# A change to a kernel

A Trainium2 kernel in raw Bass. Each change is traced through the code before it is run; then its result is given, and at the end why.

## The inputs

From the reference program:

~~~python
kernel_name = 'mk_sandwich_d1_jaxref_r8_2dea79'
~~~

The reference program's inputs, by name, type and shape:

~~~text
L0_attn_x: float32 [8, 256, 128]
L0_attn_Wk: float32 [128, 128]
L0_attn_bk: float32 [128]
L0_attn_Wq: float32 [128, 128]
L0_attn_bq: float32 [128]
L0_attn_Wv: float32 [128, 128]
L0_attn_bv: float32 [128]
L0_attn_Wlr: float32 [128, 1]
L0_attn_blr: float32 [1]
L0_attn_W1: float32 [128, 128]
L0_attn_b1: float32 [128]
L0_attn_W2: float32 [128, 128]
L0_attn_b2: float32 [128]
L0_ffn_ln_g: float32 [128]
L0_ffn_ln_b: float32 [128]
L0_ffn_rW: float32 [128, 8]
L0_ffn_rb: float32 [8]
L0_ffn_W1: float32 [8, 128, 256]
L0_ffn_b1: float32 [8, 256]
L0_ffn_W2: float32 [8, 256, 128]
L0_ffn_b2: float32 [8, 128]
~~~

## The kernel

This version passes the check below. Parts that the changes do not touch are left out, as marked.

~~~python
from contextlib import ExitStack
import concourse.bass as bass
from concourse import mybir
ALU = mybir.AluOpType
ACT = mybir.ActivationFunctionType
AX_X = mybir.AxisListType.X
F32 = mybir.dt.float32
F32R = mybir.dt.float32r
ENG = mybir.EngineType
P = 128
BLOCK = 512
LN_EPS = 1e-5
LR = 0.01
WD = 0.01
MAX_ALR = 0.1
ADAM_EPS = 1e-8
def widths(D, E, HF):
    packs = []
    for names in ((("Wk", D), ("Wv", D), ("W1", D), ("Wlr", D), ("blr", 1), ("vectors", 7 + E * HF // D)),
                  (("W2", D), ("W2T", D), ("Wq", D), ("rW", E), ("rb", E), ("b2", D))):
        pack, first = {}, 0
        for name, width in names:
            pack[name] = (first, width)
            first += width
        packs.append((pack, first))
    return packs
def memory_and_experts(nc, x, early, late, fW1, fW2, out):
    B, S, D = x.shape
    E, H, HF = fW1.shape
    N = B * S
    T = N // P
    NB = N // BLOCK
    TB = BLOCK // P
    C = HF // P
    assert D == P and H == P and T == NB * TB
    UNITS = NB * E * C
    UB = E * C
    PIECES = 4
    GRAD_SCALE = 2.0 * MAX_ALR / D
    x_v = x.rearrange("b s d -> (b s) d").rearrange("(p t) d -> p t d", p=P)
    out_v = out.rearrange("b s d -> (b s) d").rearrange("(p t) d -> p t d", p=P)
    with ExitStack() as ctx:
        def sb(name, shape, dt=F32):
            return ctx.enter_context(nc.sbuf_tensor(name, shape, dt))
        def sem(name):
            return ctx.enter_context(nc.semaphore(name))
        bank = [ctx.enter_context(nc.psum_tensor(f"bank{i}", [P, BLOCK], F32)) for i in range(8)]
# ... lines 48 to 83 left out
        RING, SPLIT_RING = 6, 5
# ... lines 85 to 89 left out
        lo_buf = [sb(f"lo_buf{i}", [P, BLOCK], F32R) for i in range(SPLIT_RING)]
        ident = sb("ident", [P, P])
        (early_at, early_width), (late_at, late_width) = widths(D, E, HF)
        early_sb = sb("early_sb", [P, early_width])
        late_sb = sb("late_sb", [P, late_width])
        def part(pack, at, name):
            first, width = at[name]
            return pack[:, first:first + width]
        wk_sb, wv_sb, w1_sb, wlr_b, blr_b, cols = (part(early_sb, early_at, n) for n in early_at)
        w2_sb, w2T_sb, wq_sb, rw_sb, rb_b, b2_stack = (part(late_sb, late_at, n) for n in late_at)
        BK, BQ, BV, B1, B2, G, BB, FB1 = range(8)
        w1n, w2n = sb("w1n", [P, P]), sb("w2n", [P, P])
        adam_tmp = sb("adam_tmp", [P, 2, P])
        gb = sb("gb", [P, 2, NB])
        gbs = sb("gbs", [P, 2])
        gb_tmp = sb("gb_tmp", [P, 2])
        bn = sb("bn", [P, 2])
        b2_hi = sb("b2_hi", [P, H], F32R)
        b2_lo = sb("b2_lo", [P, H], F32R)
# ... lines 109 to 114 left out
        minus_half = sb("minus_half", [P, TB])
        ramp = sb("ramp", [P, TB, E])
        lg, ex, pr, eq, oh1, oh2 = (kT[:, i * T * E:(i + 1) * T * E].rearrange("p (t e) -> p t e", e=E)
                                    for i in range(6))
        w_hi = sb("w_hi", [P, T, E], F32R)
        red = kT[:, 6 * T * E:7 * T * E].rearrange("p (i t) -> p i t", t=T)
        x_in = [sem(f"x_in{i}") for i in range(NB)]
        early_in, late_in, fw1_in, fw2_in = (sem(n) for n in ("early_in", "late_in", "fw1_in", "fw2_in"))
        out_done = sem("out_done")
        zeroed, ident_ready, half_ready, table_ready, ramp_ready, wpad_zero = (sem(n) for n in (
            "zeroed", "ident_ready", "half_ready", "table_ready", "ramp_ready", "wpad_zero"))
        sel_ready, fw_hi_done, fw_lo_done, b2hi_done, b2lo_done = (sem(n) for n in (
            "sel_ready", "fw_hi_done", "fw_lo_done", "b2hi_done", "b2lo_done"))
        dve_step = sem("dve_step")
        vpe_ready = [sem(f"vpe_ready{i}") for i in range(5)]
        rstd_ready = [sem(f"rstd_ready{i}") for i in range(5)]
        xn_ready, k_mm, kT_ready, v_mm, vT_ready, z1_mm, sig1_ready = (sem(n) for n in (
            "xn_ready", "k_mm", "kT_ready", "v_mm", "vT_ready", "z1_mm", "sig1_ready"))
        s1_done, h1_done, hv_done, alr_mm, alr_ready, z2_mm, sig2_ready, s2_done = (sem(n) for n in (
            "s1_done", "h1_done", "hv_done", "alr_mm", "alr_ready", "z2_mm", "sig2_ready", "s2_done"))
        e_done, u2_done, d2_done, dz2_done, dh1_mm, dh1_done, u1_done, d1_done, dz1_done = (
            sem(n) for n in ("e_done", "u2_done", "d2_done", "dz2_done", "dh1_mm", "dh1_done",
                             "u1_done", "d1_done", "dz1_done"))
        tr_mm, tr_out, q_mm, qT_ready, gw2_mm, gw1_mm, w2n_ready, w1n_ready, bn_ready = (
            sem(n) for n in ("tr_mm", "tr_out", "q_mm", "qT_ready", "gw2_mm", "gw1_mm",
                             "w2n_ready", "w1n_ready", "bn_ready"))
        rz1_mm, rsig1_ready, rh1_done, rz2_mm, rsig2_ready, r_done, r_tr = (sem(n) for n in (
            "rz1_mm", "rsig1_ready", "rh1_done", "rz2_mm", "rsig2_ready", "r_done", "r_tr"))
        x1_ready, zt_ready, zt_tr, zT_ready, zhi_done, zlo_done = (
            sem(n) for n in ("x1_ready", "zt_ready", "zt_tr",
                             "zT_ready", "zhi_done", "zlo_done"))
        lg_mm, lg_shift, ex_ready, w_ready, w_tr, wT_ready = (sem(n) for n in (
            "lg_mm", "lg_shift", "ex_ready", "w_ready", "w_tr", "wT_ready"))
        rs1_done, rs2_done, shift_ready, lg_read, dp_done = (sem(n) for n in (
            "rs1_done", "rs2_done", "shift_ready", "lg_read", "dp_done"))
        h_mm, g_done, wb_mm, t_done, hi_done, lo_done, y_mm = (sem(n) for n in (
            "h_mm", "g_done", "wb_mm", "t_done", "hi_done", "lo_done", "y_mm"))
        oT_ready, o_tr, y_ready, yn_done = (sem(n) for n in (
            "oT_ready", "o_tr", "y_ready", "yn_done"))
        TURNS = [("x", 0), ("x", 1), ("x", 2)]
        for w in range(NB + 1):
            TURNS += [turn for turn in (("dz2", w - 1), ("k", w), ("h1", w), ("dz1", w - 1), ("x", w + 3))
                      if 0 <= turn[1] < NB]
        def turn(kind, b):
            return TURNS.index((kind, b))
        WARM_UP = 24
        Y_TR, Y_STATS, Y_NORM = 1, 2, 5
        ROUTER, ROUTER_STEPS, EXP, EXP_PIECES, W_TR = 0, 3, 1, 6, 11
        R_TR, NORM_R, RESIDUAL, NORM_Z, Z_TR, Z_LOW = 3, 5, 8, 11, 13, 14
        RZ1, RZ2 = (0, 1, 2, 0), (3, 5, 6, 1)
        R_BANK = (4, 5, 4, 4)
        H_AHEAD, WB_AHEAD, T_AHEAD, HI_AHEAD, LO_AHEAD = 5, 4, 3, 3, 2
        def tiles(b):
            return range(TB * b, TB * b + TB)
        def cut(tensor, b):
            return tensor[:, b * BLOCK:(b + 1) * BLOCK]
        def tok(tensor, b):
            return tensor[:, TB * b:TB * b + TB, :]
        def col(i):
            return cols[:, i:i + 1]
        def bank3(i):
            return bank[i][:].rearrange("p (t d) -> p t d", d=P)
        block = ctx.enter_context(nc.Block())
        @block.sync
        def _(sp):
            def load_x(b):
                sp.dma_start(tok(x_tok, b), tok(x_v, b)).then_inc(x_in[b], 16)
            load_x(0)
            sp.dma_start(early_sb[:], early).then_inc(early_in, 16)
            load_x(1)
            load_x(2)
            sp.dma_start(late_sb[:], late).then_inc(late_in, 16)
            load_x(3)
            sp.dma_start(fW_raw[:].rearrange("p (e f) -> p e f", f=HF),
                         fW1.rearrange("e h f -> h e f")).then_inc(fw1_in, 16)
            sp.wait_ge(fw_lo_done, PIECES)
            sp.dma_start(fW_raw[:].rearrange("p (e h) -> p e h", h=H),
                         fW2.rearrange("e (c f) h -> f (e c) h", f=P)).then_inc(fw2_in, 16)
            for b in range(NB):
                sp.wait_ge(yn_done, b + 1)
                sp.dma_start(tok(out_v, b), tok(x1_tok, b)).then_inc(out_done, 16)
            sp.wait_ge(out_done, 16 * NB)
        @block.gpsimd
        def _(pool):
            pool.memset(ident[:], 0.0).then_inc(zeroed, 1)
            pool.wait_ge(zeroed, 1)
            pool.affine_select(out=ident[:], in_=ident[:], compare_op=ALU.not_equal, fill=1.0, base=0,
                               pattern=[[-1, P]], channel_multiplier=1).then_inc(ident_ready, 1)
            pool.memset(minus_half[:], -0.5).then_inc(half_ready, 1)
            pool.wait_ge(half_ready, 1)
            def rsqrt(ln, b):
                pool.wait_ge(vpe_ready[ln], b + 1)
                pool.tensor_tensor(rstd[:, ln, TB * b:TB * b + TB], vpe[:, ln, TB * b:TB * b + TB],
                                   minus_half[:], ALU.pow).then_inc(rstd_ready[ln], 1)
            rsqrt(LX, 0)
            rsqrt(LX, 1)
# ... lines 211 to 214 left out
            def split_weights(layer, piece, loaded, hi, lo):
                if piece == 0:
                    pool.wait_ge(loaded, 16)
                s = slice(piece * E * HF // PIECES, (piece + 1) * E * HF // PIECES)
                pool.tensor_scalar(hi[:, s], fW_raw[:, s], 1.0, 0.0, ALU.mult, ALU.add).then_inc(fw_hi_done, 1)
                pool.wait_ge(fw_hi_done, layer * PIECES + piece + 1)
                pool.tensor_tensor(lo[:, s], fW_raw[:, s], hi[:, s].bitcast(F32),
                                   ALU.subtract).then_inc(fw_lo_done, 1)
# ... lines 223 to 236 left out
            pool.wait_ge(ident_ready, 1)
            pool.tensor_tensor(sel[:], ident[:, 0:E], ident[:, E:2 * E], ALU.add).then_inc(sel_ready, 1)
            pool.wait_ge(late_in, 16)
            pool.tensor_scalar(b2_hi[:], b2_stack, 1.0, 0.0, ALU.mult, ALU.add).then_inc(b2hi_done, 1)
# ... lines 241 to 243 left out
            def clear_w(b):
                pool.wait_ge(rh1_done, b + 1)
                pool.memset(w_pad[:, TB * b:TB * b + TB, :], 0.0).then_inc(wpad_zero, 1)
# ... lines 247 to 256 left out
            def lo(n):
                pool.wait_ge(hi_done, n + 1)
                pool.tensor_tensor(lo_buf[n % SPLIT_RING][:], t_buf[n % RING], hi_buf[n % SPLIT_RING][:].bitcast(F32),
                                   ALU.subtract).then_inc(lo_done, 1)
# ... lines 261 to 277 left out
        def _(pe):
            def mm(out_, lhsT, rhs, start=True, stop=True):
                return pe.matmul(out_, lhsT, rhs, start=start, stop=stop)
            def transposed(kind, b, pieces):
                n = turn(kind, b)
                if n:
                    pe.wait_ge(tr_out, n)
                for i in range(TB):
                    last = pe.transpose(bank[7][:, i * P:(i + 1) * P], pieces(i), ident[:])
                last.then_inc(tr_mm, 1)
            def feature_major_x(b):
                pe.wait_ge(xn_ready, b + 1)
                transposed("x", b, lambda i: xn_tok[:, TB * b + i, :])
            def token_major(kind, source, b, ready):
                pe.wait_ge(ready, b + 1)
                transposed(kind, b, lambda i: source[:, b * BLOCK + i * P:b * BLOCK + (i + 1) * P])
            def k_product(b):
                pe.wait_ge(tr_out, turn("x", b) + 1)
                if b:
                    pe.wait_ge(kT_ready, b)
                mm(bank[1][:], wk_sb, cut(xnT, b)).then_inc(k_mm, 1)
            def q_product(b):
                pe.wait_ge(late_in, 16)
                if b:
                    pe.wait_ge(qT_ready, b)
                else:
                    pe.wait_ge(kT_ready, NB)
                mm(bank[1][:], wq_sb, cut(xnT, b)).then_inc(q_mm, 1)
            def v_product(b):
                if b:
                    pe.wait_ge(alr_ready, b)
                mm(bank[2][:], wv_sb, cut(xnT, b)).then_inc(v_mm, 1)
            def alr_product(b):
                pe.wait_ge(vT_ready, b + 1)
                mm(bank[2][:], wlr_b, cut(xnT, b)).then_inc(alr_mm, 1)
            def z1_product(b):
                pe.wait_ge(kT_ready, b + 1)
                if b:
                    pe.wait_ge(sig1_ready, b)
                    pe.wait_ge(s1_done, b)
                mm(bank[3][:], w1_sb, cut(kT, b)).then_inc(z1_mm, 1)
            def z2_product(b):
                pe.wait_ge(h1_done, b + 1)
                if b == 0:
                    pe.wait_ge(late_in, 16)
                else:
                    pe.wait_ge(sig2_ready, b)
                    pe.wait_ge(s2_done, b)
                mm(bank[5][:], w2_sb, cut(h1T, b)).then_inc(z2_mm, 1)
            def dh1_product(b):
                pe.wait_ge(dz2_done, b + 1)
                if b:
                    pe.wait_ge(dh1_done, b)
                mm(bank[6][:], w2T_sb, cut(dz2T, b)).then_inc(dh1_mm, 1)
            def gradient(into, left, right, b, kind, done):
                pe.wait_ge(tr_out, turn(kind, b) + 1)
                for t in tiles(b):
                    last = mm(into, left[:, t, :], right[:, t, :], start=(t == 0), stop=(t == T - 1))
                if b == NB - 1:
                    last.then_inc(done, 1)
            def keep_clock(count):
                for _ in range(count):
                    pe.transpose(bank[6][:, 0:P], ident[:], ident[:])
            pe.wait_ge(ident_ready, 1)
            keep_clock(WARM_UP)
            feature_major_x(0)
            pe.wait_ge(early_in, 16)
            k_product(0)
            feature_major_x(1)
            v_product(0)
            z1_product(0)
            k_product(1)
            alr_product(0)
            feature_major_x(2)
            for w in range(NB + 1):
                if w:
                    dh1_product(w - 1)
                    token_major("dz2", dz2T, w - 1, dz2_done)
                if w < NB:
                    z2_product(w)
                if w + 1 < NB:
                    v_product(w + 1)
                if w < NB:
                    token_major("k", kT, w, kT_ready)
                if w == NB:
                    q_product(w - 1)
                if w:
                    gradient(bank[0][:, 0:P], h1_tok, dz2_tok, w - 1, "dz2", gw2_mm)
                if w + 1 < NB:
                    z1_product(w + 1)
                if w < NB:
                    token_major("h1", h1T, w, h1_done)
                if w + 1 < NB:
                    alr_product(w + 1)
                if w:
                    token_major("dz1", dz1T, w - 1, dz1_done)
                if w + 2 < NB:
                    k_product(w + 2)
                if w + 3 < NB:
                    feature_major_x(w + 3)
                if 0 < w < NB:
                    q_product(w - 1)
                if w:
                    gradient(bank[4][:, 0:P], k_tok, dz1_tok, w - 1, "dz1", gw1_mm)
            def rz1_product(b):
                if b == 0:
                    pe.wait_ge(w1n_ready, 1)
                    pe.wait_ge(qT_ready, NB)
                if b == NB - 1:
                    pe.wait_ge(rs1_done, 1)
                mm(bank[RZ1[b]][:], w1n[:], cut(qT, b)).then_inc(rz1_mm, 1)
            def rz2_product(b):
                pe.wait_ge(rh1_done, b + 1)
                if b == 0:
                    pe.wait_ge(w2n_ready, 1)
                    pe.wait_ge(dh1_done, NB)
                if b == NB - 1:
                    pe.wait_ge(rs1_done, 2)
                mm(bank[RZ2[b]][:], w2n[:], cut(r_h1T, b)).then_inc(rz2_mm, 1)
            def r_transpose(b):
                pe.wait_ge(r_done, b + 1)
                if b == 1:
                    pe.wait_ge(rs2_done, 2)
                if b >= 2:
                    pe.wait_ge(lg_read, b)
                for i in range(TB):
                    last = pe.transpose(bank[R_BANK[b]][:, i * P:(i + 1) * P],
                                        rT[:, b * BLOCK + i * P:b * BLOCK + (i + 1) * P], ident[:])
                last.then_inc(r_tr, 1)
            def z_transpose(b):
                pe.wait_ge(zt_ready, b + 1)
                if b:
                    pe.wait_ge(zhi_done, b)
                else:
                    pe.wait_ge(dh1_done, NB)
                for i, t in enumerate(tiles(b)):
                    last = pe.transpose(bank[7][:, i * P:(i + 1) * P], zt_tok[:, t, :], ident[:])
                last.then_inc(zt_tr, 1)
            def logits(b):
                pe.wait_ge(zT_ready, b + 1)
                pe.wait_ge(x1_ready, b + 1)
                if b == 1:
                    pe.wait_ge(lg_read, 1)
                for i, t in enumerate(tiles(b)):
                    last = mm(bank[4][:, i * E:(i + 1) * E], zT[:, t * P:(t + 1) * P], rw_sb)
                last.then_inc(lg_mm, 1)
            def w_transpose(b):
                pe.wait_ge(w_ready, b + 1)
                if b == 0:
                    pe.wait_ge(x1_ready, 2)
                if b >= 2:
                    pe.wait_ge(y_ready, b - 1)
                elif b:
                    pe.wait_ge(wT_ready, b)
                for i, t in enumerate(tiles(b)):
                    last = pe.transpose(bank[5][:, i * P:(i + 1) * P], w_pad[:, t, :], ident[:])
                last.then_inc(w_tr, 1)
            rz1_product(0)
            rz1_product(1)
            rz2_product(0)
            rz1_product(2)
            r_transpose(0)
            rz2_product(1)
            rz1_product(3)
            rz2_product(2)
            rz2_product(3)
            r_transpose(1)
            z_transpose(0)
            logits(0)
            def product3(into, w_hi, w_lo, a_hi, a_lo, start, stop):
                mm(into, w_hi, a_hi, start=start, stop=False)
                mm(into, w_lo, a_hi, start=False, stop=False)
                return mm(into, w_hi, a_lo, start=False, stop=stop)
            def weights(n):
                j, i = divmod(n, UB)
                e = i // C
                pe.wait_ge(wT_ready, j + 1)
                if n >= 2 * C:
                    pe.wait_ge(t_done, n - C)
                mm(bank[2 + e % 2][:], sel[:, e:e + 1].to_broadcast([P, P]), cut(wT, j)).then_inc(wb_mm, 1)
            def hidden(n):
                j, i = divmod(n, UB)
                s = slice(i * P, (i + 1) * P)
                if i == 0:
                    pe.wait_ge(zhi_done, j + 1)
                    pe.wait_ge(zlo_done, j + 1)
                if n >= 2:
                    pe.wait_ge(g_done, n - 1)
                product3(bank[n % 2][:], fW1_hi[:, s], fW1_lo[:, s], cut(z_hi, j), cut(z_lo, j),
                         True, True).then_inc(h_mm, 1)
            def output(n):
                i = n % UB
                s = slice(i * H, (i + 1) * H)
                pe.wait_ge(lo_done, n + 1)
                product3(bank[6][:], fW2_hi[:, s], fW2_lo[:, s], hi_buf[n % SPLIT_RING][:], lo_buf[n % SPLIT_RING][:],
                         False, i == UB - 1).then_inc(y_mm, 1)
            def bias_term(j):
                if j:
                    pe.wait_ge(oT_ready, j)
                mm(bank[6][:], b2_hi[:], cut(wT, j), start=True, stop=False)
                mm(bank[6][:], b2_lo[:], cut(wT, j), start=False, stop=False)
            def final_transpose(b):
                pe.wait_ge(oT_ready, b + 1)
                pe.wait_ge(wT_ready, min(b + 2, NB))
                if b == NB - 1:
                    pe.wait_ge(y_ready, b)
                for i in range(TB):
                    last = pe.transpose(bank[5][:, i * P:(i + 1) * P],
                                        oT[:, b * BLOCK + i * P:b * BLOCK + (i + 1) * P], ident[:])
                last.then_inc(o_tr, 1)
            pe.wait_ge(fw_lo_done, 2 * PIECES)
            pe.wait_ge(rs1_done, NB)
            pe.wait_ge(rs2_done, NB)
            for n in range(4):
                hidden(n)
            w_transpose(0)
            pe.wait_ge(sel_ready, 1)
            pe.wait_ge(b2lo_done, 1)
            weights(0)
            weights(C)
            z_transpose(1)
            hidden(4)
            bias_term(0)
            logits(1)
            for j in range(NB):
                for i in range(UB):
                    n = j * UB + i
                    if n + H_AHEAD < UNITS:
                        hidden(n + H_AHEAD)
                    if n + WB_AHEAD < UNITS and (n + WB_AHEAD) % C == 0:
                        weights(n + WB_AHEAD)
                    if i == 0 and j:
                        bias_term(j)
                    output(n)
                    if i == Y_TR and j:
                        final_transpose(j - 1)
                    if i == R_TR and j + 2 < NB:
                        r_transpose(j + 2)
                    if i == Z_TR and j + 2 < NB:
                        z_transpose(j + 2)
                    if i == W_TR and j + 1 < NB:
                        w_transpose(j + 1)
                    if i == Z_TR + 1 and j + 2 < NB:
                        logits(j + 2)
            final_transpose(NB - 1)
        @block.scalar
        def _(act):
            def copy(dst, src, s, **kw):
                act.activation(dst, src, ACT.Identity, **kw).then_inc(s, 1)
            def sigmoid(b, product, source, into, bias, s):
                act.wait_ge(product, b + 1)
                act.activation(cut(into, b), source[:], ACT.Sigmoid, bias=bias).then_inc(s, 1)
            def transposed(kind, b, into):
                n = turn(kind, b)
                act.wait_ge(tr_mm, n + 1)
                act.activation(into, bank3(7), ACT.Identity).then_inc(tr_out, 1)
            def xnT_out(b):
                transposed("x", b, cut(xnT, b).rearrange("p (t d) -> p t d", d=P))
            def kT_out(b):
                act.wait_ge(k_mm, b + 1)
                copy(cut(kT, b), bank[1][:], kT_ready, bias=col(BK))
            def sig1_out(b):
                sigmoid(b, z1_mm, bank[3], sig1, col(B1), sig1_ready)
            def vT_out(b):
                act.wait_ge(v_mm, b + 1)
                copy(cut(vT, b), bank[2][:], vT_ready, bias=col(BV))
            def qT_out(b):
                act.wait_ge(q_mm, b + 1)
                copy(cut(qT, b), bank[1][:], qT_ready, bias=col(BQ))
            def alr_out(b):
                sigmoid(b, alr_mm, bank[2], alrT, blr_b, alr_ready)
            act.wait_ge(half_ready, 1)
            act.activation(gb_tmp[:, 0:1], minus_half[:, 0:1], ACT.Sigmoid).then_inc(table_ready, 1)
            xnT_out(0)
            act.wait_ge(early_in, 16)
            kT_out(0)
            xnT_out(1)
            vT_out(0)
            sig1_out(0)
            kT_out(1)
            alr_out(0)
            xnT_out(2)
            for w in range(NB + 1):
                if w:
                    transposed("dz2", w - 1, tok(dz2_tok, w - 1))
                if w < NB:
                    sigmoid(w, z2_mm, bank[5], sig2, col(B2), sig2_ready)
                if w + 1 < NB:
                    vT_out(w + 1)
                if w < NB:
                    transposed("k", w, tok(k_tok, w))
                if w == NB:
                    qT_out(w - 1)
                if w + 1 < NB:
                    sig1_out(w + 1)
                if w < NB:
                    transposed("h1", w, tok(h1_tok, w))
                if w + 1 < NB:
                    alr_out(w + 1)
                if w:
                    transposed("dz1", w - 1, tok(dz1_tok, w - 1))
                if w + 2 < NB:
                    kT_out(w + 2)
                if w + 3 < NB:
                    xnT_out(w + 3)
                if 0 < w < NB:
                    qT_out(w - 1)
            def rsig1_out(b):
                if b == 0:
                    act.wait_ge(bn_ready, 1)
                    act.wait_ge(dz1_done, NB)
                sigmoid(b, rz1_mm, bank[RZ1[b]], r_sig1, bn[:, 0:1], rsig1_ready)
            def rsig2_out(b):
                sigmoid(b, rz2_mm, bank[RZ2[b]], r_sig2, bn[:, 1:2], rsig2_ready)
            def zT_out(b):
                act.wait_ge(zt_tr, b + 1)
                copy(cut(zT, b), bank[7][:], zT_ready, scale=col(G), bias=col(BB))
                copy(cut(z_hi, b), bank[7][:], zhi_done, scale=col(G), bias=col(BB))
            def exponentials(b):
                act.wait_ge(lg_shift, b + 1)
                act.activation(tok(ex, b), tok(lg, b), ACT.Exp).then_inc(ex_ready, 1)
            def wT_out(b):
                act.wait_ge(w_tr, b + 1)
                copy(cut(wT, b), bank[5][:], wT_ready)
            rsig1_out(0)
            rsig1_out(1)
            rsig2_out(0)
            rsig1_out(2)
            rsig2_out(1)
            rsig1_out(3)
            rsig2_out(2)
            rsig2_out(3)
            zT_out(0)
            exponentials(0)
            def gelu(n):
                act.wait_ge(h_mm, n + 1)
                if n >= RING:
                    act.wait_ge(t_done, n - RING + 1)
                act.activation(g_buf[n % RING], bank[n % 2][:], ACT.Gelu,
                               bias=col(FB1 + n % UB)).then_inc(g_done, 1)
            def hi(n):
                act.wait_ge(t_done, n + 1)
                if n >= SPLIT_RING:
                    act.wait_ge(y_mm, n - SPLIT_RING + 1)
                copy(hi_buf[n % SPLIT_RING][:], t_buf[n % RING], hi_done)
            for n in range(4):
                gelu(n)
            wT_out(0)
            hi(0)
            zT_out(1)
            hi(1)
            gelu(4)
            hi(2)
# ... lines 631 to 646 left out
        def _(dve):
            steps = [0]
            def link(ins):
                steps[0] += 1
                count = steps[0]
                ins.then_inc(dve_step, 1)
                yield
                dve.wait_ge(dve_step, count)
            def run(*pieces):
                pieces = list(pieces)
                while pieces:
                    pieces = [p for p in pieces if next(p, "end") != "end"]
            def advance(pieces, count):
                for _ in range(count):
                    next(pieces, None)
            def span(b):
                return slice(TB * b, TB * b + TB)
            def statistics(ln, b, source):
                for i, t in enumerate(tiles(b)):
                    last = dve.bn_stats(stats[:, t, :], source(i, t))
                yield from link(last)
                for t in tiles(b):
                    last = dve.bn_aggr(mv[:, ln, t, :], stats[:, t, :])
                yield from link(last)
            def plus_eps(ln, b):
                dve.tensor_scalar(vpe[:, ln, span(b)], mv[:, ln, span(b), 1], LN_EPS, None,
                                  ALU.add).then_inc(vpe_ready[ln], 1)
            def normalise(ln, b, into, source, scale):
                for t in tiles(b):
                    last = dve.tensor_scalar(into[:, t, :], source[:, t, :], mv[:, ln, t, 0:1],
                                             scale[:, t:t + 1], ALU.subtract, ALU.mult)
                return last
            def x_stats(b):
                dve.wait_ge(x_in[b], 16)
                run(statistics(LX, b, lambda i, t: x_tok[:, t, :]))
                plus_eps(LX, b)
            def x_norm(b):
                dve.wait_ge(rstd_ready[LX], b + 1)
                normalise(LX, b, xn_tok, x_tok, rstd[:, LX, :]).then_inc(xn_ready, 1)
            def layer1(b):
                dve.wait_ge(sig1_ready, b + 1)
                dve.scalar_tensor_tensor(out=cut(s1, b), in0=bank[3][:], scalar=col(B1),
                                         in1=cut(sig1, b), op0=ALU.add, op1=ALU.mult).then_inc(s1_done, 1)
                dve.wait_ge(s1_done, b + 1)
                dve.tensor_tensor(cut(h1T, b), cut(s1, b), cut(kT, b), ALU.add).then_inc(h1_done, 1)
            def layer1_slope(b):
                dve.scalar_tensor_tensor(out=cut(u1T, b), in0=cut(s1, b), scalar=1.0, in1=cut(sig1, b),
                                         op0=ALU.subtract, op1=ALU.mult).then_inc(u1_done, 1)
            def layer2(b):
# ... lines 696 to 705 left out
                dve.scalar_tensor_tensor(out=cut(dpT, b), in0=cut(hvT, b), scalar=GRAD_SCALE,
                                         in1=cut(alrT, b), op0=ALU.mult, op1=ALU.mult).then_inc(dp_done, 1)
                dve.wait_ge(dp_done, b + 1)
                dve.wait_ge(d2_done, b + 1)
                dve.scalar_tensor_tensor(out=cut(dz2T, b), in0=cut(dpT, b), scalar=1.0, in1=cut(d2T, b),
                                         op0=ALU.mult, op1=ALU.mult,
                                         accum_out=gb[:, 1, b:b + 1]).then_inc(dz2_done, 1)
            def layer1_back(b):
                dve.wait_ge(dh1_mm, b + 1)
                dve.tensor_tensor(cut(dh1T, b), bank[6][:], cut(dpT, b), ALU.add).then_inc(dh1_done, 1)
                dve.wait_ge(dh1_done, b + 1)
                dve.wait_ge(d1_done, b + 1)
                dve.scalar_tensor_tensor(out=cut(dz1T, b), in0=cut(dh1T, b), scalar=1.0, in1=cut(d1T, b),
                                         op0=ALU.mult, op1=ALU.mult,
                                         accum_out=gb[:, 0, b:b + 1]).then_inc(dz1_done, 1)
            def adam(new, old, g, tmp, rcp, ready):
                yield from link(dve.tensor_scalar(tmp, g, -1.0, ADAM_EPS, ALU.mult, ALU.add))
                yield from link(dve.scalar_tensor_tensor(out=tmp, in0=g, scalar=ADAM_EPS, in1=tmp, op0=ALU.add,
                                              op1=ALU.max))
                yield from link(dve.reciprocal(rcp, tmp))
                yield from link(dve.scalar_tensor_tensor(out=tmp, in0=g, scalar=-LR, in1=rcp, op0=ALU.mult, op1=ALU.mult))
                last = dve.scalar_tensor_tensor(out=new, in0=old, scalar=1.0 - LR * WD, in1=tmp,
                                                op0=ALU.mult, op1=ALU.add)
                last.then_inc(ready, 1)
            x_stats(0)
            x_stats(1)
            x_norm(0)
            x_stats(2)
            x_norm(1)
            x_stats(3)
            x_norm(2)
            dve.wait_ge(early_in, 16)
            x_norm(3)
            for w in range(NB + 1):
                if w < NB:
                    layer1(w)
                if w:
                    layer1_back(w - 1)
                if w < NB:
                    layer1_slope(w)
                    layer2(w)
            dve.wait_ge(late_in, 16)
            dve.wait_ge(gw2_mm, 1)
            run(adam(w2n[:], w2_sb, bank[0][:, 0:P], adam_tmp[:, 0, :], adam_tmp[:, 1, :], w2n_ready))
            dve.wait_ge(dz1_done, NB)
            run(link(dve.tensor_reduce(gbs[:], gb[:], AX_X, ALU.add)))
            run(adam(bn[:], cols[:, B1:B1 + 2], gbs[:], gb_tmp[:], gb[:, 0, 0:2], bn_ready))
            dve.wait_ge(w2n_ready, 1)
            dve.wait_ge(gw1_mm, 1)
            run(adam(w1n[:], w1_sb, bank[4][:, 0:P], adam_tmp[:, 0, :], adam_tmp[:, 1, :], w1n_ready))
            dve.wait_ge(bn_ready, 1)
            def retrieve1(b):
                dve.wait_ge(rsig1_ready, b + 1)
                dve.scalar_tensor_tensor(out=cut(r_sig1, b), in0=bank[RZ1[b]][:], scalar=bn[:, 0:1],
                                         in1=cut(r_sig1, b), op0=ALU.add, op1=ALU.mult).then_inc(rs1_done, 1)
                dve.wait_ge(rs1_done, b + 1)
                dve.wait_ge(qT_ready, b + 1)
                dve.tensor_tensor(cut(r_h1T, b), cut(r_sig1, b), cut(qT, b), ALU.add).then_inc(rh1_done, 1)
            def retrieve2(b):
                dve.wait_ge(rsig2_ready, b + 1)
                dve.scalar_tensor_tensor(out=cut(r_sig2, b), in0=bank[RZ2[b]][:], scalar=bn[:, 1:2],
                                         in1=cut(r_sig2, b), op0=ALU.add, op1=ALU.mult).then_inc(rs2_done, 1)
                dve.wait_ge(rs2_done, b + 1)
                dve.tensor_tensor(cut(rT, b), cut(r_sig2, b), cut(r_h1T, b), ALU.add).then_inc(r_done, 1)
            def norm_r(b):
                dve.wait_ge(r_tr, b + 1)
                yield from statistics(LR_, b, lambda i, t: bank[R_BANK[b]][:, i * P:(i + 1) * P])
                plus_eps(LR_, b)
            def residual(b):
                dve.wait_ge(rstd_ready[LR_], b + 1)
                for i, t in enumerate(tiles(b)):
                    last = dve.scalar_tensor_tensor(out=x1_tok[:, t, :], in0=bank[R_BANK[b]][:, i * P:(i + 1) * P],
                                                    scalar=rstd[:, LR_, t:t + 1], in1=x_tok[:, t, :],
                                                    op0=ALU.mult, op1=ALU.add)
                last.then_inc(x1_ready, 1)
                dve.tensor_tensor(shift[:, 0, span(b)], mv[:, LR_, span(b), 0], rstd[:, LR_, span(b)],
                                  ALU.mult).then_inc(shift_ready, 1)
                yield
                dve.wait_ge(x1_ready, b + 1)
                yield from statistics(L1, b, lambda i, t: x1_tok[:, t, :])
                dve.tensor_scalar(vpe[:, LZ, span(b)], mv[:, L1, span(b), 1], 1.0 + LN_EPS, LN_EPS * LN_EPS,
                                  ALU.mult, ALU.add).then_inc(vpe_ready[LZ], 1)
                plus_eps(L1, b)
            def norm_z(b):
                dve.wait_ge(rstd_ready[LZ], b + 1)
                normalise(L1, b, zt_tok, x1_tok, rstd[:, LZ, :]).then_inc(zt_ready, 1)
            def z_low(b):
                dve.wait_ge(zhi_done, b + 1)
                dve.tensor_tensor(cut(z_lo, b), cut(zT, b), cut(z_hi, b).bitcast(F32),
                                  ALU.subtract).then_inc(zlo_done, 1)
            def wide(v):
                return v.unsqueeze(2).to_broadcast([P, TB, E])
            def small(i, b):
                return red[:, i, span(b)]
            MX, SM, RS, M1, F1, M2, F2, DN = range(8)
            def first_largest(b, source, most, rank, onehot):
                yield from link(dve.tensor_reduce(small(most, b), source, AX_X, ALU.max))
                yield from link(dve.tensor_tensor(tok(eq, b), source, wide(small(most, b)), ALU.is_equal))
                yield from link(dve.tensor_tensor(tok(eq, b), tok(eq, b), ramp[:], ALU.mult))
                yield from link(dve.tensor_reduce(small(rank, b), tok(eq, b), AX_X, ALU.max))
                yield from link(dve.tensor_tensor(tok(onehot, b), tok(eq, b), wide(small(rank, b)),
                                                  ALU.is_equal))
            def router(b):
                if b == 0:
                    dve.wait_ge(ramp_ready, 1)
                dve.wait_ge(lg_mm, b + 1)
                dve.tensor_tensor(tok(lg, b), bank[4][:, 0:TB * E].rearrange("p (t e) -> p t e", e=E),
                                  rb_b.unsqueeze(1).to_broadcast([P, TB, E]), ALU.add).then_inc(lg_read, 1)
                yield
                dve.wait_ge(lg_read, b + 1)
                yield from link(dve.tensor_reduce(small(MX, b), tok(lg, b), AX_X, ALU.max))
                dve.tensor_tensor(tok(lg, b), tok(lg, b), wide(small(MX, b)),
                                  ALU.subtract).then_inc(lg_shift, 1)
                for _ in range(EXP_PIECES if b else 1):
                    yield
                dve.wait_ge(ex_ready, b + 1)
                yield from link(dve.tensor_reduce(small(SM, b), tok(ex, b), AX_X, ALU.add))
                yield from link(dve.reciprocal(small(RS, b), small(SM, b)))
                yield from link(dve.tensor_tensor(tok(pr, b), tok(ex, b), wide(small(RS, b)), ALU.mult))
                yield from first_largest(b, tok(pr, b), M1, F1, oh1)
                yield from link(dve.scalar_tensor_tensor(out=tok(ex, b), in0=tok(oh1, b), scalar=-2.0,
                                                         in1=tok(pr, b), op0=ALU.mult, op1=ALU.add))
                yield from first_largest(b, tok(ex, b), M2, F2, oh2)
                dve.tensor_tensor(tok(oh1, b), tok(oh1, b), tok(oh2, b), ALU.add)
                yield from link(dve.tensor_tensor(small(DN, b), small(M1, b), small(M2, b), ALU.add))
                dve.tensor_tensor(tok(oh1, b), tok(oh1, b), tok(pr, b), ALU.mult)
                yield from link(dve.tensor_scalar(small(DN, b), small(DN, b), 1e-8, None, ALU.max))
                yield from link(dve.reciprocal(small(RS, b), small(DN, b)))
                yield from link(dve.tensor_tensor(tok(pr, b), tok(oh1, b), wide(small(RS, b)), ALU.mult))
                yield from link(dve.tensor_copy(tok(w_hi, b), tok(pr, b)))
                dve.wait_ge(wpad_zero, b + 1)
                dve.tensor_copy(w_pad[:, TB * b:TB * b + TB, 0:E], tok(w_hi, b).bitcast(F32))
                dve.tensor_tensor(w_pad[:, TB * b:TB * b + TB, E:2 * E], tok(pr, b),
                                  tok(w_hi, b).bitcast(F32), ALU.subtract).then_inc(w_ready, 1)
            def weigh(n):
                dve.wait_ge(g_done, n + 1)
                if n % C == 0:
                    dve.wait_ge(wb_mm, n // C + 1)
                if n >= RING:
                    dve.wait_ge(lo_done, n - RING + 1)
                dve.tensor_tensor(t_buf[n % RING], g_buf[n % RING], bank[2 + n // C % 2][:],
                                  ALU.mult).then_inc(t_done, 1)
            def y_stats(b):
                dve.wait_ge(o_tr, b + 1)
                dve.wait_ge(rstd_ready[L1], b + 1)
                for i, t in enumerate(tiles(b)):
                    last = dve.scalar_tensor_tensor(out=y_tok[:, t, :], in0=x1_tok[:, t, :],
                                                    scalar=rstd[:, L1, t:t + 1],
                                                    in1=bank[5][:, i * P:(i + 1) * P],
                                                    op0=ALU.mult, op1=ALU.add)
                last.then_inc(y_ready, 1)
                yield
                dve.wait_ge(y_ready, b + 1)
                yield from statistics(LY, b, lambda i, t: y_tok[:, t, :])
                plus_eps(LY, b)
            def y_norm(b):
                dve.wait_ge(rstd_ready[LY], b + 1)
                dve.wait_ge(shift_ready, b + 1)
                yield from link(dve.scalar_tensor_tensor(out=shift[:, 1, span(b)], in0=mv[:, LY, span(b), 0],
                                                         scalar=-1.0, in1=rstd[:, LY, span(b)],
                                                         op0=ALU.mult, op1=ALU.mult))
                yield from link(dve.tensor_tensor(shift[:, 1, span(b)], shift[:, 1, span(b)],
                                                  shift[:, 0, span(b)], ALU.subtract))
                for t in tiles(b):
                    last = dve.tensor_scalar(y_tok[:, t, :], y_tok[:, t, :], rstd[:, LY, t:t + 1],
                                             shift[:, 1, t:t + 1], ALU.mult, ALU.add)
                yield from link(last)
                dve.tensor_tensor(tok(x1_tok, b), tok(x1_tok, b), tok(y_tok, b), ALU.add).then_inc(yn_done, 1)
            retrieve1(0)
            retrieve1(1)
            retrieve2(0)
            retrieve1(2)
            run(norm_r(0))
            retrieve1(3)
            run(residual(0))
            retrieve2(1)
            norm_z(0)
            retrieve2(2)
            retrieve2(3)
            run(norm_r(1))
            z_low(0)
            run(router(0), residual(1))
            norm_z(1)
            for n in range(T_AHEAD):
                weigh(n)
                if n == 1:
                    z_low(1)
            for j in range(NB):
                result_stats, result = y_stats(j - 1), y_norm(j - 1)
                routing = router(j + 1)
                r_stats, x1 = norm_r(j + 2), residual(j + 2)
                for i in range(UB):
                    n = j * UB + i
                    if n + T_AHEAD < UNITS:
                        weigh(n + T_AHEAD)
                    if j:
                        if i >= Y_STATS:
                            advance(result_stats, 2)
                        if i >= Y_NORM:
                            advance(result, 2)
                    if j + 1 < NB and i >= ROUTER:
                        advance(routing, ROUTER_STEPS if i < W_TR - 1 else UB * UB)
                    if j + 2 < NB:
                        if i >= NORM_R:
                            advance(r_stats, 2)
                        if i >= RESIDUAL:
                            advance(x1, 2)
                        if i == NORM_Z:
                            norm_z(j + 2)
                        if i == Z_LOW:
                            z_low(j + 2)
            run(y_stats(NB - 1))
            run(y_norm(NB - 1))
_OUTS = [((8, 256, 128), 'float32')]
def kernel(**inputs):
    import numpy as _np
    import concourse.bacc as _bacc
    from concourse import mybir as _mybir
    from concourse.bass_utils import run_bass_kernel_spmd as _run
    a = {name[3:]: _np.asarray(value) for name, value in inputs.items()}
    E, D, HF = a["ffn_W1"].shape
    vectors = [a[f"attn_{n}"] for n in ("bk", "bq", "bv", "b1", "b2")] + [a["ffn_ln_g"], a["ffn_ln_b"]]
    parts = {
        "Wk": a["attn_Wk"], "Wv": a["attn_Wv"], "W1": a["attn_W1"],
        "Wlr": _np.broadcast_to(a["attn_Wlr"], (D, D)), "blr": _np.broadcast_to(a["attn_blr"], (D, 1)),
        "vectors": _np.stack(vectors + list(a["ffn_b1"].reshape(-1, D)), axis=1),
        "W2": a["attn_W2"], "W2T": a["attn_W2"].T, "Wq": a["attn_Wq"], "rW": a["ffn_rW"],
        "rb": _np.broadcast_to(a["ffn_rb"], (D, E)),
# ... lines 934 to 938 left out
    for name, value in (("x", a["attn_x"]), ("early", early), ("late", late), ("fW1", a["ffn_W1"]),
# ... lines 940 to 942 left out
        args.append(nc.dram_tensor(f"in_{name}_dram", value.shape, _mybir.dt.from_np(value.dtype),
                                   kind="ExternalInput").ap())
    for i, (shape, dtype) in enumerate(_OUTS):
        dt = _mybir.dt.from_np(_np.dtype(dtype))
        args.append(nc.dram_tensor(f"out_{i}_dram", shape, dt, kind="ExternalOutput").ap())
# ... lines 948 to 951 left out
~~~

## The check

Each version is built for the chip and then run in the instruction-level simulator with its race detector on. The run must end, and the outputs must be finite and agree with the reference within bounds. A version can fail by a data race, a semaphore race, a deadlock, NaN or inf, wrong values, a read of memory that it has not written, or a refusal by the build. The simulator fills memory that was never written with NaN and refuses most reads of bytes that still belong to an earlier tile.

## Change 1, to the kernel above

~~~diff
--- before.py
+++ after.py
@@ -158,10 +158,11 @@
         def turn(kind, b):
             return TURNS.index((kind, b))
         WARM_UP = 24
+        KEEP = (2, 4, 4, 12, 4, 6, 6, 8)
         Y_TR, Y_STATS, Y_NORM = 1, 2, 5
         ROUTER, ROUTER_STEPS, EXP, EXP_PIECES, W_TR = 0, 3, 1, 6, 11
         R_TR, NORM_R, RESIDUAL, NORM_Z, Z_TR, Z_LOW = 3, 5, 8, 11, 13, 14
-        RZ1, RZ2 = (0, 1, 2, 0), (3, 5, 6, 1)
+        RZ1, RZ2 = (0, 1, 2, 0), (3, 5, 6, 2)
         R_BANK = (4, 5, 4, 4)
         H_AHEAD, WB_AHEAD, T_AHEAD, HI_AHEAD, LO_AHEAD = 5, 4, 3, 3, 2
         def tiles(b):
@@ -335,11 +336,11 @@
                     last = mm(into, left[:, t, :], right[:, t, :], start=(t == 0), stop=(t == T - 1))
                 if b == NB - 1:
                     last.then_inc(done, 1)
-            def keep_clock(count):
+            def keep_clock(scratch, count):
                 for _ in range(count):
-                    pe.transpose(bank[6][:, 0:P], ident[:], ident[:])
+                    pe.transpose(bank[scratch][:, 0:P], ident[:], ident[:])
             pe.wait_ge(ident_ready, 1)
-            keep_clock(WARM_UP)
+            keep_clock(6, WARM_UP)
             feature_major_x(0)
             pe.wait_ge(early_in, 16)
             k_product(0)
@@ -360,7 +361,7 @@
                 if w < NB:
                     token_major("k", kT, w, kT_ready)
                 if w == NB:
-                    q_product(w - 1)
+                    q_product(1)
                 if w:
                     gradient(bank[0][:, 0:P], h1_tok, dz2_tok, w - 1, "dz2", gw2_mm)
                 if w + 1 < NB:
@@ -375,14 +376,17 @@
                     k_product(w + 2)
                 if w + 3 < NB:
                     feature_major_x(w + 3)
-                if 0 < w < NB:
-                    q_product(w - 1)
+                if w == NB - 1:
+                    q_product(0)
                 if w:
                     gradient(bank[4][:, 0:P], k_tok, dz1_tok, w - 1, "dz1", gw1_mm)
+            for b in range(2, NB):
+                q_product(b)
+            keep_clock(7, KEEP[0])
             def rz1_product(b):
                 if b == 0:
                     pe.wait_ge(w1n_ready, 1)
-                    pe.wait_ge(qT_ready, NB)
+                pe.wait_ge(qT_ready, NB)
                 if b == NB - 1:
                     pe.wait_ge(rs1_done, 1)
                 mm(bank[RZ1[b]][:], w1n[:], cut(qT, b)).then_inc(rz1_mm, 1)
@@ -392,7 +396,7 @@
                     pe.wait_ge(w2n_ready, 1)
                     pe.wait_ge(dh1_done, NB)
                 if b == NB - 1:
-                    pe.wait_ge(rs1_done, 2)
+                    pe.wait_ge(rs1_done, 3)
                 mm(bank[RZ2[b]][:], w2n[:], cut(r_h1T, b)).then_inc(rz2_mm, 1)
             def r_transpose(b):
                 pe.wait_ge(r_done, b + 1)
@@ -434,15 +438,20 @@
                 last.then_inc(w_tr, 1)
             rz1_product(0)
             rz1_product(1)
+            keep_clock(7, KEEP[1])
             rz2_product(0)
             rz1_product(2)
+            keep_clock(7, KEEP[2])
             r_transpose(0)
             rz2_product(1)
             rz1_product(3)
             rz2_product(2)
             rz2_product(3)
+            keep_clock(7, KEEP[3])
+            z_transpose(0)
+            pe.wait_ge(rs2_done, 3)
+            keep_clock(6, KEEP[4])
             r_transpose(1)
-            z_transpose(0)
             logits(0)
             def product3(into, w_hi, w_lo, a_hi, a_lo, start, stop):
                 mm(into, w_hi, a_hi, start=start, stop=False)
@@ -487,12 +496,15 @@
                 last.then_inc(o_tr, 1)
             pe.wait_ge(fw_lo_done, 2 * PIECES)
             pe.wait_ge(rs1_done, NB)
-            pe.wait_ge(rs2_done, NB)
             for n in range(4):
                 hidden(n)
+                keep_clock(6, KEEP[5])
+            keep_clock(6, KEEP[6])
             w_transpose(0)
+            keep_clock(6, KEEP[7])
             pe.wait_ge(sel_ready, 1)
             pe.wait_ge(b2lo_done, 1)
+            pe.wait_ge(rs2_done, NB)
             weights(0)
             weights(C)
             z_transpose(1)
@@ -567,7 +579,7 @@
                 if w < NB:
                     transposed("k", w, tok(k_tok, w))
                 if w == NB:
-                    qT_out(w - 1)
+                    qT_out(1)
                 if w + 1 < NB:
                     sig1_out(w + 1)
                 if w < NB:
@@ -580,8 +592,10 @@
                     kT_out(w + 2)
                 if w + 3 < NB:
                     xnT_out(w + 3)
-                if 0 < w < NB:
-                    qT_out(w - 1)
+                if w == NB - 1:
+                    qT_out(0)
+            for b in range(2, NB):
+                qT_out(b)
             def rsig1_out(b):
                 if b == 0:
                     act.wait_ge(bn_ready, 1)
@@ -749,10 +763,10 @@
             run(adam(w2n[:], w2_sb, bank[0][:, 0:P], adam_tmp[:, 0, :], adam_tmp[:, 1, :], w2n_ready))
             dve.wait_ge(dz1_done, NB)
             run(link(dve.tensor_reduce(gbs[:], gb[:], AX_X, ALU.add)))
-            run(adam(bn[:], cols[:, B1:B1 + 2], gbs[:], gb_tmp[:], gb[:, 0, 0:2], bn_ready))
             dve.wait_ge(w2n_ready, 1)
             dve.wait_ge(gw1_mm, 1)
-            run(adam(w1n[:], w1_sb, bank[4][:, 0:P], adam_tmp[:, 0, :], adam_tmp[:, 1, :], w1n_ready))
+            run(adam(w1n[:], w1_sb, bank[4][:, 0:P], adam_tmp[:, 0, :], adam_tmp[:, 1, :], w1n_ready),
+                adam(bn[:], cols[:, B1:B1 + 2], gbs[:], gb_tmp[:], gb[:, 0, 0:2], bn_ready))
             dve.wait_ge(bn_ready, 1)
             def retrieve1(b):
                 dve.wait_ge(rsig1_ready, b + 1)
@@ -881,9 +895,9 @@
             retrieve2(1)
             norm_z(0)
             retrieve2(2)
-            retrieve2(3)
             run(norm_r(1))
             z_low(0)
+            retrieve2(3)
             run(router(0), residual(1))
             norm_z(1)
             for n in range(T_AHEAD):
~~~

### Trace

1. The diff in order.
   - Constants: new `KEEP` (8 entries, indices 0..7). `RZ2` becomes (3, 5, 6, 2), so rz2(3) moves from bank 1 to bank 2.
   - `keep_clock` gains a bank argument; warm-up stays in bank 6.
   - PE q products: q(1) at w==NB, q(0) at w==NB-1, q(2..3) after the loop, then `keep_clock(7, 2)`.
   - `rz1_product` waits qT_ready NB every time; rz2(3) waits rs1_done 3 instead of 2.
   - Fillers go to bank 7 between the retrieval products. z_transpose(0) moves ahead of r_transpose(1), with `rs2_done >= 3` and a bank 6 filler between them.
   - `rs2_done >= NB` moves from before hidden(0) to before weights(0); bank 6 fillers surround hidden and w_transpose(0).
   - ACT: the qT_out calls move to match.
   - DVE: adam(bn) is interleaved with adam(w1n); retrieve2(3) moves after z_low(0).

2. Sizes. The output (8, 256, 128) gives N = 2048, T = 16, NB = 4, TB = 4. Every `KEEP` index used, 0 to 7, exists.

3. Do the q products still pair with their evacuations? On PE, q(0) comes in w=3, q(1) in w=4 before gradient dz2, then q(2), q(3) after gradient dz1. On ACT, qT_out(0) ends w=3, qT_out(1) follows transposed dz2 in w=4, then transposed dz1, then qT_out(2), qT_out(3). q(0) waits kT_ready 4; kT_out(3) is issued in w=1, so this is met. q(b) waits qT_ready b, giving 1, 2, 3: bank 1 is free each time. q_mm and qT_ready each count 0,1,2,3 in order. No cycle: token_major dz1 on PE precedes q(2), and its evacuation precedes qT_out(2).

4. Can a later q read find xnT overwritten? q(0) now reads xnT cut 0 in w=3 instead of w=1. The printed writers of xnT are only the `xnT_out` calls, the last in w=0. The declarations of xnT and qT are among the omitted lines, so an overlay is not visible. Phase-two ACT writers follow qT_out(3), which waits q_mm 4, and retrieve1 on DVE follows rsig1_ready. The printed lines show no overwrite.

5. Bank 7 fillers. Before `keep_clock(7, KEEP[0])`, gradient dz1 for b=3 waited `tr_out >= turn("dz1",3)+1`. TURNS ends with ("dz1", 3), so every ACT read of bank 7 has completed. The next reader is zT_out(0), which waits zt_tr 1 from z_transpose(0). Fillers KEEP[1], [2], [3] all precede that transpose, and no bank 7 filler follows it. Closed. `pe.transpose` with fp32 ident into 128 PSUM columns is the form already used for warm-up, legal for TensorE.

6. rz1 banks 0, 1, 2, 0. Bank 0 held gw2; DVE waited w2n_ready before adam(w1n), and rz1(0) waits w1n_ready. Bank 1 is covered by qT_ready 4. Bank 2 was last read by alr_out(3), an ACT instruction earlier than qT_out(3); the Trainium skill gives ScalarE's queue as strict FIFO, and token_major/h1 handoffs also precede. Bank 0 for rz1(3) is guarded by rs1_done 1.

7. Is bank 2 free when rz2(3) writes it? Its occupant is rz1(2), read by rsig1_out(2) on ACT and by the first instruction of retrieve1(2) on DVE. DVE order is retrieve1(0), (1), (2), (3), so rs1_done 3 is the completion of retrieve1(2)'s bank read, which itself waited rsig1_ready 3. Both readers are ordered before the write. An old wait of 2 would not by itself have covered that read; the diff raises it.

8. Who later overwrites bank 2? `weights(0)` writes bank 2+0. `rs2_done >= 4` now stands right before it, and retrieve2(3) is the fourth incrementer; its instruction waited rsig2_ready 4. weights(C) in bank 3 replaces rz2(0), also covered.

9. hidden(0..3) write banks 0 and 1 without rs2_done 4. Bank 0's last occupant is rz1(3), bank 1's is rz1(1); both are read by retrieve1, and `rs1_done >= NB` remains. rz2(3) no longer uses bank 1, so the moved wait was not needed there.

10. Bank 6 fillers. rz2(2) in bank 6 is read by rsig2_out(2) and retrieve2(2). retrieve2 order is 0, 1, 2, 3, so rs2_done 3 means retrieve2(2)'s read completed. It precedes `keep_clock(6, KEEP[4])`. All later bank 6 accesses until the first output evacuation are by PE, and `bias_term(0)` opens with start=True after the last filler, so no accumulation group is open in bank 6 while a filler clears its bits. This matters because the Trainium skill's PSUM page says a starting matmul clears the whole bank's written bits in its quadrants.

11. Bank 5: r_transpose(1) waits rs2_done 2, w_transpose(0) waits x1_ready 2. Bank 4: logits(0) waits x1_ready 1, after residual(0). Unchanged guards.

12. Deadlock walk. PE reaches z_transpose(0) needing zt_ready 1. DVE: retrieve1(0), (1), retrieve2(0), retrieve1(2), norm_r(0), retrieve1(3), residual(0), retrieve2(1), norm_z(0). norm_r(0) needs r_transpose(0), issued earlier; retrieve1(3) needs rz1(3), issued before. None needs r_transpose(1). Then rs2_done 3 needs retrieve2(2), fed by rz2(2), issued. r_transpose(1) then feeds norm_r(1). z_low(0) needs zhi_done 1 from ACT zT_out(0), which comes after rsig2_out(3), fed by rz2(3), issued. retrieve2(3) follows, needing only rsig2_ready 4.

13. Next leg: router(0) needs logits(0), issued. ACT exponentials(0) then unblocks, then gelu(0), (1), letting hidden(2), (3) pass g_done 1 and 2. w_transpose(0) needs w_ready 1 from router(0) and x1_ready 2 from residual(1). Both are beyond retrieve2(3), and rs2_done 4 is already reached. The omitted Pool order serves vpe_ready in LR/LZ/L1 sequence, and that sequence of increments on DVE is unchanged. No cycle.

14. Did the removed early rs2_done order protect g_buf? gelu(0) follows exponentials(0), which waits lg_shift 1, produced by DVE after retrieve2(3) and after its self-wait on rs2_done 4. The final rT write precedes lg_shift on DVE; later r_transpose(3) waits r_done 4. Layouts of g_buf are omitted, but a chain remains.

15. Interleaved adam. Round one issues w1n step (count k+1) and bn step (k+2); round two waits k+1, issues k+3, waits k+2, issues k+4. All dve_step increments come from the Vector queue, and each wait covers its own piece's last write. Temporaries are disjoint: adam_tmp against gb_tmp and gb[:,0,0:2]. gb is overwritten only after the linked reduce into gbs completed. adam_tmp reuse follows `w2n_ready >= 1`. bn_ready and w1n_ready are each incremented once; readers wait for them. ACT rsig1_out(0) waits bn_ready, no cycle with PE, since neither adam needs rz1.

16. Weighing. No fault appears in the printed lines. The riskiest new access is rz2(3) writing bank 2, closed by `pe.wait_ge(rs1_done, 3)` before it and `pe.wait_ge(rs2_done, NB)` before weights(0). The bank 6 filler is closed by `rs2_done >= 3`. Residual doubt lies in the omitted buffer overlays, chiefly xnT's longer life. The forecast is a pass.

Verdict before the run: it passes the check (chance of passing: 87 in 100).

### Result

The version passed the check.

## Why change 1 passed

A near version failed with a data race:

~~~text
PsumBankConflict: PSUM bank conflict (core 0): Activation READ(bank1) and the earlier PE WRITE(bank1) both use PSUM bank 1, partitions 0-31, and nothing orders them: the earlier instruction is PE instruction #168 and engine Activation is only synchronized with PE instructions through #164.
Prior Instruction I-587 :  PE Matmult wait:S[qT_ready]>=2 out=[dt.float32@bank1_set:[[512, 128], [1, 512]]] in=[dt.float32@qT_set+512:[[2048, 128], [1, 512]], dt.float32@w1n_set:[[128, 128], [1, 128]]] start_tensor_calc=True stop_tensor_calc=True tile_size=(128, 128) tile_position=(0, 0)  update:S[rz1_mm]++1
[cut]
~~~

From that version to this one:

~~~diff
--- before.py
+++ after.py
@@ -387,5 +387,5 @@
                 if b == 0:
                     pe.wait_ge(w1n_ready, 1)
-                pe.wait_ge(qT_ready, b + 1)
+                pe.wait_ge(qT_ready, NB)
                 if b == NB - 1:
                     pe.wait_ge(rs1_done, 1)
~~~

The place most easily broken is bank 1, passed from the q products to `rz1_product(1)`. The change puts q(2) and q(3) right before the retrieval products. ACT must finish reading q(3) from bank 1 in `qT_out(3)` before rz1(1) writes there. `pe.wait_ge(qT_ready, NB)` ensures it, since the fourth increment comes with that read. At b = 0 it already covers the later calls, because PE issues them afterwards.

The near version had `pe.wait_ge(qT_ready, b + 1)`. Its message shows the matmul into bank 1 with `wait:S[qT_ready]>=2`. `q_product(3)` had already waited for `qT_ready` 3, so that wait added nothing, and `w1n_ready` comes from DVE's adam, which does not wait for qT_out(3). The message names PE #168 and says Activation is synchronized only through #164. By the printed order, if #164 is q(3), two `KEEP[0]` transposes and rz1(0) follow, and rz1(1) is #168. The Activation read is not identified; it is likely `qT_out(3)`.

The rule is in the message: uses of one PSUM bank in the same 32-partition quadrant by two engines need an order. The skill's PSUM page agrees. The kernel before the change had the NB wait under `if b == 0`.

The other moved bank, rz2(3) into bank 2, is held by `rs1_done` 3 before it and `rs2_done` NB before `weights(0)`.

On a chip. No chip run of this version is shown, and a pass in the simulator leaves that open.

The trace in hindsight. The forecast was right. Step 6 decided the near version's point, "Bank 1 is covered by qT_ready 4", though in one clause and without saying that the b = 0 wait alone suffices. Steps 7 to 10 closed the other bank moves. Steps 4 and 14 rested on left-out buffer declarations, and step 13 on left-out Pool order; the pass settles these for the simulator only.

To carry over. When products that use a PSUM bank are moved right before another product into that bank, check that the wait demands the count of the last evacuation there, not the count of the data slice the new product reads.
